# A change to a kernel

A Trainium2 kernel in Tile. Each change is traced through the code before it is run; then its result is given, and at the end why.

## The inputs

From the reference program:

~~~python
kernel_name = 'mk_gnn_resnorm_d1_gnn_r16_0762b3'
~~~

The reference program's inputs, by name, type and shape:

~~~text
x: float32 [512, 768]
src: int32 [16896]
dst: int32 [16896]
L0_gnn_W1: float32 [768, 6144]
L0_gnn_a_src1: float32 [8, 768]
L0_gnn_a_dst1: float32 [8, 768]
L0_gnn_b1: float32 [6144]
L0_gnn_W2: float32 [6144, 768]
L0_gnn_a_src2: float32 [1, 768]
L0_gnn_a_dst2: float32 [1, 768]
L0_gnn_b2: float32 [768]
~~~

## The kernel

This version passes the check below. Parts that the changes do not touch are left out, as marked.

~~~python
from contextlib import ExitStack
import concourse.bass as bass
import concourse.tile as tile
from concourse import mybir
from concourse._compat import with_exitstack
from concourse.masks import make_identity
F32 = mybir.dt.float32
F16 = mybir.dt.float16
BF16 = mybir.dt.bfloat16
I32 = mybir.dt.int32
U16 = mybir.dt.uint16
AF = mybir.ActivationFunctionType
ALU = mybir.AluOpType
AX = mybir.AxisListType
NEG_SLOPE = 0.2
EPS_DEN = 1e-16
EPS_LN = 1e-5
NO_EDGE = -1e30
TINY = 1e-18
DIGIT = 4096.0
ROUND = 1.5 * 2 ** 23 * DIGIT
def kernel_body(tc: tile.TileContext, *args):
    with ExitStack() as ctx:
        flags = ctx.enter_context(tc.tile_pool(name="flags", bufs=1))
        ctx.enter_context(tc.manual_schedule())
        flag = flags.tile([1, 1], I32, name="flag")
        again = gat_pass(tc, flag, *args)
        with tc.If(again != 0, label="again"):
            gat_pass(tc, None, *args)
# ... lines 30 to 46 left out
):
    nc = tc.nc
    P = 128
    N, D = x.shape
    H = a_src1.shape[0]
    E = src.shape[0]
    NT = N // P
    DC = D // P
    HALF = D // 2
    EC = E // P
    EH = EC // 2
    HK = DC // 2
    HN = N // 2
    SQ = 32
    L, R = slice(0, HALF), slice(HALF, D)
    assert N == NT * P and NT == 4 and D == DC * P and E == EC * P and EC == 2 * EH and EH <= P
    assert N <= 512 and HALF <= 512 and DC == 2 * HK
    const = ctx.enter_context(tc.tile_pool(name="const", bufs=1))
    keep = ctx.enter_context(tc.tile_pool(name="keep", bufs=1))
    wpool = ctx.enter_context(tc.tile_pool(name="weights", bufs=1))
    hpool = ctx.enter_context(tc.tile_pool(name="hpool", bufs=2))
    small = ctx.enter_context(tc.tile_pool(name="small", bufs=4))
    qpool = ctx.enter_context(tc.tile_pool(name="qpool", bufs=4))
    drows = ctx.enter_context(tc.tile_pool(name="drows", bufs=2, space=bass.MemoryType.DRAM))
    xdram = ctx.enter_context(tc.tile_pool(name="xdram", bufs=1, space=bass.MemoryType.DRAM))
    counting = ExitStack()
    ohp = counting.enter_context(tc.tile_pool(name="onehot", bufs=1))
    tr = ctx.enter_context(tc.tile_pool(name="tr", bufs=2, space=bass.MemoryType.PSUM))
    bc = ctx.enter_context(tc.tile_pool(name="bc", bufs=1, space=bass.MemoryType.PSUM))
    mm = counting.enter_context(tc.tile_pool(name="mm0", bufs=3, space=bass.MemoryType.PSUM))
    held = counting.enter_context(tc.tile_pool(name="held", bufs=2, space=bass.MemoryType.PSUM))
    def row_bcast(ap_row):
        return bass.AP(tensor=ap_row.tensor, offset=ap_row.offset, ap=[[0, P], [1, D]])
    idx_i = ohp.tile([EH, 2, 2, P], I32, name="idx_i")
    for j, v in enumerate((dst, src)):
        nc.sync.dma_start(idx_i[:, j], v.rearrange("(r c p) -> c r p", p=P, c=EH))
    def load_x():
        t_ = hpool.tile([P, NT, D], F32, name="hs")
        for t in range(NT):
            nc.sync.dma_start(t_[:, t, :], x[t * P:(t + 1) * P, :])
        return t_
    W1, W2, A = {}, {}, {}
    def load_w(W, h, slot, m):
        t1 = w1_halves[1] if slot == "w1" else wpool.tile([P, HK, HALF], F32, name=f"{slot}t1")
        upper = m[:HK * P, :].rearrange("(k p) d -> p k d", p=P)
        nc.sync.dma_start(t1, upper[:, :, L])
        nc.gpsimd.dma_start(t1, upper[:, :, R], accum_op=ALU.add)
        rows_ = w1_rows if slot == "w1" else wpool.tile([P, DC, D], F32, name=f"{slot}r")
# ... lines 95 to 97 left out
        def rest():
            nc.gpsimd.dma_start(W[h][0][:, :, R], m[HK * P:, R].rearrange("(k p) d -> p k d", p=P),
                                accum_op=ALU.add)
        return rest
    TH = 2 * P
    def third(rows_, k, n):
        return rows_[:, 2 * k:2 * k + 2, n * TH:(n + 1) * TH]
    def square(t_, j):
        return t_[:, j * 2 * TH:(j + 1) * 2 * TH].rearrange("p (k n) -> p k n", k=2)
    CHUNKS = {"w1": ((0, 3), (2, 5), (1, 4)), "w2": ((0, 1), (2, 3), (4, 5))}
    def add_up(o, i):
        nc.gpsimd.dma_start(o, i, accum_op=ALU.add)
    def thirds_of(m, slot, flat, rows_):
        chunks = CHUNKS[slot]
        def part(k, n):
            lo, hi = chunks[k]
            return m[lo * P:(hi + 1) * P, n * TH:(n + 1) * TH].rearrange("(k p) d -> p k d", p=P)[:, ::hi - lo]
        def load_rows(k):
            for j, c in enumerate(chunks[k]):
                nc.sync.dma_start(rows_[:, 2 * k + j, :], m[c * P:(c + 1) * P, :])
        def load_pairs():
            pair_ = flat(1)
            for j, (p, k0, k1, n) in enumerate((("P13", 0, 2, 2), ("P12", 0, 1, 0))):
                B_[p] = square(pair_, j)
                nc.sync.dma_start(B_[p], part(k0, n))
                add_up(B_[p], part(k1, n))
        def load_four(*names):
            four = flat(4)
            for j, p in enumerate(("P11", "P10")):
                B_[p] = square(four, j)
                if p in names:
                    nc.sync.dma_start(B_[p], part(0, 1))
            add_up(B_["P11"], part(1, 1))
        raw = {(k, n): third(rows_, k, n) for k in range(3) for n in range(3)}
        B_ = dict(P8=raw[0, 2], P9=raw[0, 0], P5=raw[0, 1], P14=raw[2, 1], P4=raw[2, 0], P0=raw[1, 2], P3=raw[2, 2],
                  P7=raw[1, 0], P1=raw[1, 1])
        def op(o, a, b, how):
            def do():
                if o in ("P6", "P2"):
                    B_[o] = square(flat(2), ("P6", "P2").index(o))
                nc.vector.tensor_tensor(B_[o], B_[a], B_[b], op=how)
            return do
# ... lines 140 to 143 left out
    def load_thirds(h):
        tiles = {}
        def flat(j):
            if j not in tiles:
                tiles[j] = wpool.tile([P, HK, HALF], F32, name=f"w2t{j}").rearrange("p k n -> p (k n)")
            return tiles[j]
        rows_ = wpool.tile([P, DC, D], F32, name="w2r")
# ... lines 151 to 158 left out
    def load_second(h):
        B_, part, load_rows, load_pairs, load_four, ops = thirds_of(w2[h * D:(h + 1) * D, :], "w1", w1_sums.get, w1_rows)
        def load_rest():
            load_rows(2)
            add_up(B_["P14"], part(0, 1))
            load_rows(1)
            add_up(B_["P1"], part(1, 2))
            add_up(B_["P0"], B_["P12"])
            load_four("P11", "P10")
            add_up(B_["P10"], B_["P1"])
        ops["P7"] = lambda: add_up(B_["P7"], B_["P6"])
        return B_, ops, load_pairs, lambda: load_rows(0), load_rest
    def load_w1(h, slot="w2"):
        return load_w(W1, h, slot, w1[:, h * D:(h + 1) * D])
    def load_w2(h, slot):
        return load_w(W2, h, slot, w2[h * D:(h + 1) * D, :])
    def load_a(h, a_s, a_d):
        A[h] = []
        for name, a in (("a_s", a_s), ("a_d", a_d)):
            v = wpool.tile([P, D], F32, name=name)
            nc.sync.dma_start(v, row_bcast(a))
            A[h].append(v)
    x_sb = hpool.tile([P, NT, D], F32, name="hs")
    w1_rows = wpool.tile([P, DC, D], F32, name="w1r")
    w1_halves = {j: wpool.tile([P, HK, HALF], F32, name=f"w1t{j}") for j in (1, 2, 4)}
    w1_sums = {j: t_.rearrange("p k n -> p (k n)") for j, t_ in w1_halves.items()}
    W1[0] = [w1_rows[:, :HK], w1_rows[:, HK:]]
    def block(m, r, cols):
        return m[r * HK * P:(r + 1) * HK * P, cols].rearrange("(k p) d -> p k d", p=P)
# ... lines 188 to 198 left out
    b1_rows = ohp.tile([H * DC, P], F32, name="b1_rows")
# ... lines 200 to 203 left out
    def sums_by_dma(W_, m, slot):
        lo_, hi_, t1_ = W_
        t2, t4 = (w1_halves[j] if slot == "w1" else wpool.tile([P, HK, HALF], F32, name=f"{slot}t{j}") for j in (2, 4))
        for t_, cols in ((t2, R), (t4, L)):
            nc.sync.dma_start(t_, block(m, 1, cols))
        additions = [lambda: nc.gpsimd.dma_start(t2, t1_, accum_op=ALU.add),
                     lambda: nc.gpsimd.dma_start(t4, t2, accum_op=ALU.add)]
        return dict(P1=lo_[:, :, L], P2=hi_[:, :, L], P3=hi_[:, :, R], P4=t4, P5=t1_, P6=t2,
                    P7=lo_[:, :, R]), additions
    B0, additions0 = sums_by_dma(W1[0], w1_0, "w1")
    load_a(0, a_src1[0], a_dst1[0])
    zeros = ohp.tile([P, 512], BF16, name="zeros")
    nc.vector.memset(zeros, 0.0)
    idle = bc.tile([P, 512], F32, name="bc")
    def keep_warm(n):
        for _ in range(n):
            nc.tensor.matmul(idle, zeros[:, :P], zeros, start=True, stop=True)
    keep_warm(7)
    nodes = ohp.tile([P, N], F16, name="nodes")
    nc.gpsimd.iota(nodes, pattern=[[1, N]], base=0, channel_multiplier=0,
                   allow_small_or_imprecise_dtypes=True)
    ident = const.tile([P, P], F32, name="ident")
    make_identity(nc, ident)
    eps_ln = const.tile([P, 1], F32, name="eps_ln")
    nc.vector.memset(eps_ln, EPS_LN)
    ones = const.tile([P, 1], F32, name="ones")
    nc.vector.memset(ones, 1.0)
    picks = const.tile([P, 2], F32, name="picks")
# ... lines 232 to 234 left out
    far = const.tile([P, 1], F32, name="far")
    nc.vector.memset(far, -NO_EDGE)
    minus_round = const.tile([P, 1], F32, name="minus_round")
    nc.vector.memset(minus_round, -ROUND)
    tiny = const.tile([P, 1], F32, name="tiny")
    nc.vector.memset(tiny, TINY)
    wide = keep.tile([P, 2, SQ], F32, name="wide")
    nc.vector.memset(wide, 0.0)
    xT = keep.tile([P, DC, N], F32, name="xT")
    def turn_x(t, r):
        ps = mm.tile([P, 512], F32, name="mm")
        for k in range(HK):
            nc.tensor.transpose(ps[:, k * P:(k + 1) * P], x_sb[:, t, (r * HK + k) * P:(r * HK + k + 1) * P], ident)
        nc.scalar.copy(xT[:, r * HK:(r + 1) * HK, t * P:(t + 1) * P],
                       ps[:, :HALF].rearrange("p (k n) -> p k n", n=P))
    general = flag is None
    idx_f = ohp.tile([EH, 2, 2, P], F32, name="idx_f")
    if general:
        nc.vector.tensor_copy(idx_f, idx_i)
        idx = ohp.tile([P, 2, EC], F32, name="idx")
        psi = tr.tile([P, 512], F32, name="tr")
# ... lines 256 to 260 left out
    else:
        B = 32
        blocks = []
        for c in range(EC):
# ... lines 265 to 267 left out
            lo, hi = b - (m - b * B < slack), b + ((b + 1) * B - m < slack)
            blocks.append(range(max(lo, 0), min(hi, N // B - 1) + 1))
        assert max(map(len, blocks)) <= 2
        QC = EC // NT
        QW = QC + QC % 2
        base = ohp.tile([P, EC], F32, name="base")
        two = ohp.tile([P, NT, QW], F16, name="two")
        rel = ohp.tile([P, NT, QW], F16, name="rel")
        weight = ohp.tile([P, 3, NT, QW], BF16, name="weight")
        def fill(values, put):
            lo = 0
            while lo < EC:
                hi = lo + 1
                while hi < EC and values[hi] == values[lo] and hi % QC:
                    hi += 1
                put(lo, hi, float(values[lo]))
                lo = hi
# ... lines 285 to 291 left out
        offsets = ohp.tile([P, B, QW], F16, name="offsets")
# ... lines 293 to 296 left out
        psi = tr.tile([P, 512], F32, name="tr")
# ... lines 298 to 301 left out
        fold = ohp.tile([P, EC], F32, name="fold")
        low = ohp.tile([P, EC], F32, name="low")
        nc.vector.tensor_scalar(fold, psi[:, EC:2 * EC], float(HN), -float(HN), op0=ALU.is_ge, op1=ALU.mult)
        nc.vector.tensor_tensor(low, psi[:, EC:2 * EC], fold, op=ALU.add)
        nc.vector.tensor_tensor(rel[:, :, :QC], quarters(psi[:, :EC]), quarters(base), op=ALU.subtract)
        nc.gpsimd.tensor_scalar(weight[:, 2, :, :QC], quarters(fold), -(DIGIT - 1) / HN, 1.0, op0=ALU.mult, op1=ALU.add)
        nc.vector.scalar_tensor_tensor(two, rel, float(B), two, op0=ALU.is_ge, op1=ALU.mult)
        nc.vector.scalar_tensor_tensor(rel, two, -float(B), rel, op0=ALU.mult, op1=ALU.add)
        nc.gpsimd.tensor_tensor(weight[:, 1], weight[:, 2], two, op=ALU.mult)
        nc.gpsimd.tensor_tensor(weight[:, 0], weight[:, 2], weight[:, 1], op=ALU.subtract)
    cnt = keep.tile([P, NT, N], F32, name="cnt")
    absent = keep.tile([P, NT, N], BF16, name="absent")
    xS = keep.tile([P, 3, HK, HN], F32, name="xS")
    scr = keep.tile([P, D], BF16, name="scr")
    V = keep.tile([P, DC, 2], F32, name="V")
    V2 = keep.tile([P, DC], F32, name="V2")
    al2 = keep.tile([P, 2, NT], F32, name="al2")
    own2 = keep.tile([P, NT], F32, name="own2")
    def left(aT, s):
        a11, a12 = aT[:, :HK, :HN], aT[:, HK:, :HN]
        a21, a22 = aT[:, :HK, HN:], aT[:, HK:, HN:]
        tt = nc.vector.tensor_tensor
        return dict(P1=a11, P2=a12, P3=s[:, 2], P4=a22, P5=s[:, 0], P6=s[:, 1], P7=a21), [
            lambda: tt(s[:, 0], a21, a22, op=ALU.subtract),
            lambda: tt(s[:, 1], s[:, 0], a11, op=ALU.subtract),
            lambda: tt(a21, a11, a21, op=ALU.subtract),
            lambda: tt(s[:, 2], a12, s[:, 1], op=ALU.add),
        ]
    def right(W_, slot):
        lo, hi, t1 = W_
        b11, t3, b21, b22 = lo[:, :, L], lo[:, :, R], hi[:, :, L], hi[:, :, R]
        t2, t4 = (w1_halves[j] if slot == "w1" else wpool.tile([P, HK, HALF], F32, name=f"{slot}t{j}") for j in (2, 4))
        tt = nc.vector.tensor_tensor
        return dict(P1=b11, P2=b21, P3=b22, P4=t4, P5=t1, P6=t2, P7=t3), [
            lambda: tt(t2, t1, b22, op=ALU.add),
            lambda: tt(t4, t2, b21, op=ALU.add),
        ]
    def product(ps, A_, B_, p, i, start, between=None):
        for k in range(HK):
            if between and k == HK - 1:
                between()
            nc.tensor.matmul(ps[:, :HALF], A_[p][:, k, i * P:(i + 1) * P], B_[p][:, k, :],
                             start=start and k == 0, stop=k == HK - 1, skip_group_check=True)
    HS, AL, BC = {}, {}, {}
    def new_alpha(h):
        AL[h] = (wide[:, h % 2, :NT], small.tile([P, NT], F32, name="al_d"))
    def half_logits(h, t):
        return [lambda al=al, a=a, sign=sign: nc.vector.scalar_tensor_tensor(
            scr, HS[h][:, t, :], sign, a, op0=ALU.mult, op1=ALU.mult, accum_out=al[:, t:t + 1])
            for al, a, sign in zip(AL[h], A[h], (1.0, -1.0))]
    def logits(h, feats, t):
        for al, a, sign in zip(AL[h], A[h], (1.0, -1.0)):
            nc.vector.scalar_tensor_tensor(scr, feats[:, t, :], sign, a, op0=ALU.mult,
                                           op1=ALU.mult, accum_out=al[:, t:t + 1])
    def projection(h, XA, B_):
        HS[h] = hpool.tile([P, NT, D], F32, name="hs")
        new_alpha(h)
        return by_halves(HS[h], XA, B_)
    def by_halves(hs, XA, B_):
        bank = {}
        tt = nc.vector.tensor_tensor
        def pair(p, i, start, empty):
            def multiply():
                if start:
                    bank[i] = mm.tile([P, 512], F32, name="mm")
                product(bank[i], XA, B_, p, i, start)
            return multiply, lambda: empty(i, bank[i][:, :HALF])
# ... lines 369 to 378 left out
    STEPS = dict(P8=("a", (1, 2), 1.0), P13=("x", (1, 2), -1.0), P9=("b", (1, 0), 1.0), P2=("y", (0, 0), 1.0),
# ... lines 380 to 382 left out
    def by_thirds(dest, A_, B_, order, fresh, by_dma=()):
        bank, begun, free = {}, set(), list(passed)
        def out(o):
            return dest[:, 2 * o[0]:2 * o[0] + 2, o[1] * TH:(o[1] + 1) * TH]
        def step(p):
            chain, o, sign = STEPS[p]
            copied = fresh and o not in begun
            begun.add(o)
            def multiply(between=None):
                first = chain not in bank
                if first:
                    bank[chain] = mm.tile([P, 512], F32, name="mm")
                for i in range(2):
                    for k in range(2):
                        if between and i == k == 1:
                            between()
                        nc.tensor.matmul(bank[chain][:, i * TH:(i + 1) * TH], A_[p][:, k, i * P:(i + 1) * P], B_[p][:, k, :],
                                         start=first and i == k == 0, stop=k == 1, skip_group_check=True)
            def empty():
                ps = bank[chain].rearrange("p (i n) -> p i n", i=2)
                if copied:
                    nc.scalar.activation(out(o), ps, AF.Copy, scale=sign)
                elif p in by_dma:
                    free.append(free.pop(0))
                    part = free[-1].rearrange("p (i n) -> p i n", i=2)
                    nc.scalar.activation(part, ps, AF.Copy, scale=sign)
                    nc.gpsimd.dma_start(out(o), part, accum_op=ALU.add)
                else:
                    nc.vector.tensor_tensor(out(o), out(o), ps, op=ALU.add if sign > 0 else ALU.subtract)
            return multiply, empty
        return [step(p) for p in order]
    def project_by_thirds(h, A_, B_):
        HS[h] = hpool.tile([P, NT, D], F32, name="hs")
        new_alpha(h)
        return by_thirds(HS[h], A_, B_, ("P8", "P13", "P9", "P2", "P4", "P12", "P6", "P0", "P1", "P10", "P5", "P14", "P11", "P7", "P3"),
                         True)
    def second_by_thirds(h, A_, B_):
        return by_thirds(h2, A_, B_, ("P13", "P2", "P8", "P4", "P12", "P9", "P6", "P0", "P1", "P14", "P10", "P5", "P11", "P7", "P3"),
                         False, ("P13", "P2", "P8", "P0", "P7", "P3") if h + 2 < H else ("P13", "P2", "P8", "P0"))
    def second(A_, B_):
        bank = {}
        def pair(p, i, start, acc, new):
            def multiply(between=None):
                if start:
                    bank[i] = mm.tile([P, 512], F32, name="mm")
                product(bank[i], A_, B_, p, i, start, between)
            def empty():
                a, ps = acc(i), bank[i][:, :HALF]
                if new:
                    nc.scalar.copy(a, ps)
                else:
                    nc.vector.tensor_tensor(a, a, ps, op=ALU.subtract if p == "P7" else ALU.add)
            return multiply, empty
# ... lines 436 to 445 left out
    def weight_sums():
        nc.vector.tensor_tensor(W1[0][2], W1[0][0][:, :, L], W1[0][0][:, :, R], op=ALU.add)
        additions0[0]()
        nc.gpsimd.dma_start(W1[0][0][:, :, R], block(w1_0, 1, R), accum_op=ALU.add)
        additions0[1]()
        load_w1(1, "w2")()
        B_, additions1 = sums_by_dma(W1[1], w1[:, D:2 * D], "w2")
        for f in additions1:
            f()
        return B_
    b1T = const.tile([P, H * DC], F32, name="b1T")
    nb1T = const.tile([P, H * DC], F32, name="nb1T")
    def counted(t, ps):
        nc.scalar.copy(cnt[:, t, :], ps[:, :N])
        nc.scalar.activation(absent[:, t, :], ps[:, :N], AF.Relu, bias=far, scale=NO_EDGE)
    deferred = []
    def counted_in_digits(t, ps, steps):
        both = ps[:, :HN]
        if steps:
            st = ohp.tile([P, HN + 1], F32, name="steps")
            nc.scalar.activation(st[:, 1:], both, AF.Copy, scale=0.5)
            nc.scalar.activation(st[:, :1], ps[:, HN - 1:HN], AF.Copy, scale=-0.5)
            both = ohp.tile([P, HN], F32, name="both")
            nc.vector.tensor_tensor(both, st[:, 1:], st[:, :HN], op=ALU.subtract)
        upper = ohp.tile([P, HN], F32, name="upper", bufs=2)
        def higher():
            nc.scalar.activation(upper, both, AF.Identity, bias=minus_round, scale=-1.0)
            nc.scalar.activation(cnt[:, t, HN:], upper, AF.Copy, bias=-ROUND / DIGIT, scale=-1.0 / DIGIT)
        def lower():
            nc.vector.scalar_tensor_tensor(cnt[:, t, :HN], upper, ROUND, both, op0=ALU.add, op1=ALU.add)
        def mask():
            nc.scalar.activation(absent[:, t, :], cnt[:, t, :], AF.Relu, bias=far, scale=NO_EDGE)
        return higher, lower, mask
    def first_projection(h, XA, B_, between):
        HS[h] = hs = hpool.tile([P, NT, D], F32, name="hs")
        new_alpha(h)
        bank = {}
        def step(p, over, i, out, op):
            def multiply():
                if over is None:
                    bank[p, i] = (held if p == "P1" else mm).tile([P, 512], F32, name="held" if p == "P1" else "mm")
                else:
                    bank[p, i] = bank[over, i]
                product(bank[p, i], XA, B_, p, i, over is None)
            def empty():
                ps, o = bank[p, i][:, :HALF], out(i)
                if op is None:
                    nc.scalar.copy(o, ps)
                else:
                    nc.vector.tensor_tensor(o, o, ps, op=op)
            return multiply, empty, op is not None
        steps = [
            ("P1", None, lambda i: hs[:, i, L], None),
# ... lines 499 to 505 left out
        def firsts():
            for k in range(HK):
                if k == HK - 1:
                    between()
                for i in range(2):
                    if k == 0:
                        bank["P1", i] = held.tile([P, 512], F32, name="held")
                    nc.tensor.matmul(bank["P1", i][:, :HALF], XA["P1"][:, k, i * P:(i + 1) * P], B_["P1"][:, k, :],
                                     start=k == 0, stop=k == HK - 1, skip_group_check=True)
# ... lines 515 to 518 left out
    def spread(h):
        BC[h] = tr.tile([P, 512], F32, name="tr")
        for t in range(NT):
            nc.tensor.transpose(BC[h][:, t * P:(t + 1) * P],
                                AL[h][0][:, t:t + 1].to_broadcast([P, P]), ident)
    def row_out(h):
        turned = small.tile([P, SQ], F32, name="turned", bufs=1)
        nc.vector.transpose(turned, wide[:, h % 2, :])
        row = drows.tile([NT, P], F32, name="drow")
        for j in range(P // SQ):
            nc.sync.dma_start(row[:, j * SQ:(j + 1) * SQ], turned[j * SQ:j * SQ + NT, :])
        BC[h] = qpool.tile([P, N], F32, name="q")
        r = row[:, :]
        nc.sync.dma_start(BC[h], bass.AP(tensor=r.tensor, offset=r.offset, ap=[[0, P], [1, N]]))
    def lift(h, t):
        q = BC[h] if 0 < h < H and t + 1 == NT else qpool.tile([P, N], F32, name="q")
        nc.scalar.activation(q, BC[h][:, :N], AF.Identity, bias=AL[h][1][:, t:t + 1], scale=-1.0)
        return q
    def leak(q):
        nc.vector.scalar_tensor_tensor(q, q, NEG_SLOPE, q, op0=ALU.mult, op1=ALU.min)
    def rank(q, t):
        nmax = small.tile([P, 1], F32, name="nmax")
        nc.vector.tensor_tensor_reduce(out=q, in0=q, in1=(cnt if folded else absent)[:, t, :], scale=1.0,
                                       scalar=-NO_EDGE / 2 if folded else -NO_EDGE, op0=ALU.add, op1=ALU.min, accum_out=nmax)
        if folded:
            dens[t] = small.tile([P, 1], F32, name="den")
            nc.scalar.activation(q, q, AF.Exp, bias=nmax, scale=-1.0, accum_out=dens[t])
        else:
            nc.scalar.activation(q, q, AF.Exp, bias=nmax, scale=-1.0)
        return q
    folded, dens = [], {}
    def logarithm(tiles):
        nc.scalar.activation(cnt[:, tiles, :], cnt[:, tiles, :], AF.Ln, bias=tiny)
        folded.append(True)
    def fold_count(t):
        nc.vector.tensor_tensor(cnt[:, t, :], absent[:, t, :], cnt[:, t, :], op=ALU.subtract)
    def turn_b1():
        psb = mm.tile([P, 512], F32, name="mm")
        nc.tensor.transpose(psb[:, :H * DC], b1_rows, ident[:H * DC, :H * DC])
        nc.scalar.copy(b1T, psb[:, :H * DC])
        nc.scalar.activation(nb1T, psb[:, :H * DC], AF.Copy, scale=-1.0)
    XA, xsums = left(xT, xS)
    def rest_of_x():
        if not general:
            for t in range(2):
                turn_x(t, 1)
    items = first_projection(0, XA, B0, rest_of_x)
    again = None
    if not general:
        S = 2
# ... lines 569 to 577 left out
        assert max(hits.values()) * P < DIGIT / 2 and (DIGIT + 1) * max(hits.values()) * P < 2 ** 24
        cps, done = {}, set()
        od = ohp.tile([P, B, 2, NT, QW], BF16, name="odw", bufs=1)
        def destinations(q_):
            here = ohp.tile([P, B, QW], BF16, name="here")
            nc.vector.tensor_tensor(here, rel[:, q_, :].unsqueeze(1).to_broadcast([P, B, QW]), offsets, op=ALU.is_equal)
            nc.vector.tensor_tensor(od[:, :, :, q_, :], here.unsqueeze(2).to_broadcast([P, B, 2, QW]),
                                    weight[:, :2, q_, :].unsqueeze(1).to_broadcast([P, B, 2, QW]), op=ALU.mult)
        def inside():
            below = ohp.tile([P, NT, QW], F16, name="below")
            nc.vector.tensor_scalar(below, rel, float(B), None, op0=ALU.is_lt)
            nc.vector.scalar_tensor_tensor(below, rel, 0.0, below, op0=ALU.is_ge, op1=ALU.mult, accum_out=found)
        nidx = ohp.tile([P, EC], F32, name="nidx")
        def by_steps(b):
            return b * B // P == S
        hot = {}
        def one_hot(c, steps):
            hot[c, steps] = o = ohp.tile([P, HN], BF16, name="os", bufs=48)
            if steps:
                nc.scalar.activation(o, nodes[:, :HN], AF.Sign, bias=nidx[:, c:c + 1])
            else:
                nc.vector.tensor_scalar(o, nodes[:, :HN], low[:, c:c + 1], None, op0=ALU.is_equal)
        def kinds(batch, steps):
            return [c for c in batch if any(by_steps(b) == steps for b in blocks[c])]
        def sources(chunks, between):
            for j, c in enumerate(chunks):
                if j == len(chunks) // 2:
                    for f in between:
                        f()
                one_hot(c, False)
        queues = [[] for _ in range(0, P, B)]
        def count(batch, rest):
            for c, b in ((c, b) for c in batch for b in blocks[c]):
                queues[b * B % P // B].append((c, b, hot[c, by_steps(b)]))
            while any(queues) and (rest or all(queues) or sum(map(len, queues)) > 3):
                for c, b, h_ in [q_.pop(0) for q_ in queues if q_]:
                    t, r = b * B // P, b * B % P
                    if t not in cps:
                        pool, name = (bc, "bc") if t == S else (tr, "tr")
                        cps[t] = pool.tile([P, 512], F32, name=name)
                    nc.tensor.matmul(cps[t][r:r + B, :HN], od[:, :, b - blocks[c][0], c // QC, c % QC], h_,
                                     start=todo[b] == hits[b], stop=todo[b] == 1,
                                     tile_position=(0, r), skip_group_check=True)
                    todo[b] -= 1
            for t in range(NT):
                if t not in done and all(todo[b] == 0 for b in range(t * P // B, (t + 1) * P // B)):
                    higher, lower, mask = counted_in_digits(t, cps[t], t == S)
                    if n + 2 < len(batches):
                        higher()
                        waiting.append(lower)
                        masks.append(mask)
                    else:
                        deferred.append((higher, lower, mask))
                    done.add(t)
        turns = {3: [(2, 0), (3, 0), (2, 1), (3, 1)]}
        keep_warm(1)
        found = const.tile([P, 1], F32, name="found")
        wholes = len(items)
        s1, s2, s3, s4 = xsums
        def ask():
            nc.vector.tensor_scalar(flag, pst[:1, :1], -1.0, float(E), op0=ALU.mult, op1=ALU.add)
        def half(t, j):
            return lambda: half_logits(0, t)[j]()
        ahead_of = {1: [lambda: B1.update(weight_sums()), ask, s1]}
        extra = {0: [inside], 1: [s2, s4], 3: [s3], 5: [half(0, 0), half(0, 1), half(1, 0)],
                 6: [half(2, 0), half(3, 0)], 7: [half(t, 1) for t in range(1, NT)]}
        B1 = {}
        wants = [3, 6, 8, 10, 12, 14, 16, 18]
        batches = []
        for ours, theirs in ((16, 0), (6, 8), (8, 8), (13, 4), (13, 4), (13, 4), (13, 3), (13, 2), (4, 0)):
            take = [order[k][:m] for k, m in ((False, ours), (True, theirs))]
            del order[False][:ours], order[True][:theirs]
            batches.append(take[0][:ours // 2] + take[1] + take[0][ours // 2:])
        assert not any(order.values())
        pos, made, quarter, waiting, masks = 0, set(), EC // NT, [], []
        for n, batch in enumerate(batches):
# ... lines 654 to 676 left out
            while n < len(wants) and pos < wants[n]:
# ... lines 678 to 682 left out
                if on_vector:
                    waiting.append(empty)
                else:
                    empty()
# ... lines 687 to 699 left out
            if n + 1 == len(batches):
                spread(0)
                q = [lift(0, t) for t in range(2)]
                for t in range(2):
                    leak(q[t])
                count(batch, True)
                (higher, lower, mask), last_tile = deferred
                higher()
                lower()
                q.append(lift(0, 2))
                rank(q[0], 0)
                mask()
                rank(q[1], 1)
                q.append(lift(0, 3))
                last_tile[0]()
                leak(q[2])
            if n == 0:
                pst = mm.tile([P, 512], F32, name="mm")
                nc.tensor.matmul(pst[:1, :1], found, ones, start=True, stop=True)
            if n == 3:
                again = nc.values_load(flag[:1, :1], min_val=0, max_val=E)
            if n + 1 < len(batches):
                count(batch, False)
        assert not extra and not waiting and pos == len(items) and len(done) == NT
    else:
        for t in range(NT):
            ps = mm.tile([P, 512], F32, name="mm")
            for c in range(EC):
                o1 = ohp.tile([P, P], BF16, name="od", bufs=4)
                o2 = ohp.tile([P, N], BF16, name="os", bufs=32)
# ... lines 730 to 749 left out
        spread(0)
        q = [lift(0, t) for t in range(NT)]
        for t in range(NT - 1):
            leak(q[t])
        for t in range(NT - 1):
            rank(q[t], t)
    counting.close()
    mm = ctx.enter_context(tc.tile_pool(name="mm", bufs=5, space=bass.MemoryType.PSUM))
    late = ctx.enter_context(tc.tile_pool(name="late", bufs=1))
    h2 = late.tile([P, NT, D], F32, name="h2")
    pass_ = late.tile([P, 2, 2 * TH], F32, name="pass")
    veiled = absent.rearrange("p t n -> p (t n)").bitcast(F32).rearrange("p (j n) -> p j n", j=2)
    passed = [t_[:, j] for t_ in (pass_, veiled) for j in range(2)]
    u2 = pass_.rearrange("p j n -> p (j n)")[:, :2 * HALF].rearrange("p (i n) -> p i n", i=2)
    gT = late.tile([P, DC, N], F32, name="gT")
    gS = late.tile([P, 3, HK, HN], F32, name="gS")
    PT = late.tile([P, NT, N], F32, name="PT")
    pS = late.tile([P, 3, 2, HN], F32, name="pS")
    work = ctx.enter_context(tc.tile_pool(name="work", bufs=2))
    def weigh(q, t, scale=True):
        if folded:
            den = dens.pop(t)
        else:
            den = small.tile([P, 1], F32, name="den")
            nc.vector.scalar_tensor_tensor(q, q, 1.0, cnt[:, t, :], op0=ALU.mult, op1=ALU.mult,
                                           accum_out=den)
        rden = small.tile([P, 1], F32, name="rden")
        nc.vector.tensor_scalar(rden, den, EPS_DEN, None, op0=ALU.add)
        nc.vector.reciprocal(rden, rden)
        if scale:
            nc.vector.tensor_scalar(q, q, rden, None, op0=ALU.mult)
        return rden
    def turn(q, t):
        ps = tr.tile([P, 512], F32, name="tr")
        for s in range(NT):
            nc.tensor.transpose(ps[:, s * P:(s + 1) * P], q[:, s * P:(s + 1) * P], ident)
        nc.scalar.copy(PT[:, :, t * P:(t + 1) * P], ps[:, :N].rearrange("p (s d) -> p s d", d=P))
    parted = {}
    def turn_out(q, t, rden=None):
        if rden is not None:
            nc.scalar.activation(q, q, AF.Copy, scale=rden)
        apart = pS[:, t].rearrange("p k n -> p (k n)") if t < 3 else work.tile([P, N], F32, name="nr")
        apart = apart.bitcast(U16)
        nc.scalar.copy(apart.rearrange("p (h n) -> p h n", h=2), q.bitcast(U16).rearrange("p (n h) -> p h n", h=2))
        parted[t] = work.tile([P, N], F32, name="zr", bufs=3).bitcast(U16)
        nc.sync.dma_start(parted[t].rearrange("p (j d) -> p j d", d=P), apart, transpose=True)
    def turn_in(t):
        nc.scalar.copy(PT.rearrange("p s n -> p (s n)").bitcast(U16).rearrange("p (s n h) -> p s n h", s=NT, h=2)[
            :, :, t * P:(t + 1) * P, :], parted.pop(t).rearrange("p (h s d) -> p s d h", h=2, s=NT))
    def elu(h, c, z, cols, name, spare=None):
        j = h * DC + c
        n = z.shape[-1]
        neg = work.tile([P, n], F32, name=f"n{name}")
        pos = work.tile([P, n], F32, name=f"z{name}", bufs=3 if name == "r" else 2) if spare is None else spare
        nc.scalar.activation(neg, z, AF.Relu, bias=nb1T[:, j:j + 1], scale=-1.0)
        nc.scalar.activation(pos, z, AF.Relu, bias=b1T[:, j:j + 1])
        nc.scalar.activation(neg, neg, AF.Exp, scale=-1.0)
        return lambda: nc.vector.scalar_tensor_tensor(gT[:, c, cols], neg, -1.0, pos, op0=ALU.add, op1=ALU.add)
    near, far_ = slice(0, HN), slice(HN, N)
    def left_sums(h, ends=None):
        hs = HS[h]
        a11, a12, a21, a22 = hs[:, :2, L], hs[:, 2:, L], hs[:, :2, R], hs[:, 2:, R]
        s1, s2, s4 = (gS.rearrange("p a k n -> p a (k n)")[:, j, :].rearrange("p (k n) -> p k n", k=2)
                      for j in range(3))
        if ends is not None:
            s2 = ends[:, :D].rearrange("p (k n) -> p k n", k=2)
        tt = nc.vector.tensor_tensor
# ... lines 817 to 822 left out
    def right_sums():
        b11, b12, b21, b22 = PT[:, :2, near], PT[:, :2, far_], PT[:, 2:, near], PT[:, 2:, far_]
        t1, t2, t4 = pS[:, 0], pS[:, 1], pS[:, 2]
        tt = nc.vector.tensor_tensor
        return dict(P1=b11, P2=b21, P3=b22, P4=t4, P5=t1, P6=t2, P7=b12), [
            lambda: tt(t1, b11, b12, op=ALU.add),
            lambda: tt(t2, t1, b22, op=ALU.add),
            lambda: tt(b12, b12, b22, op=ALU.add),
            lambda: tt(t4, t2, b21, op=ALU.add),
        ]
    def mixed(h, A_, B_, fill, ends=()):
        tt = nc.vector.tensor_tensor
        behind = []
        def some(c, j):
            for f in fill[c][j]:
                f()
        for c in range(HK):
            u = work.tile([P, HN], F32, name="u")
            w = work.tile([P, HN], F32, name="w")
            zr = work.tile([P, N], F32, name="zr", bufs=3)
            bank = {}
            def part(p, over=None):
                if over is None:
                    bank[p] = mm.tile([P, 512], F32, name="mm")
                else:
                    bank[p] = bank[over]
                for k in range(2):
                    nc.tensor.matmul(bank[p][:, :HN], A_[p][:, k, c * P:(c + 1) * P], B_[p][:, k, :],
                                     start=over is None and k == 0, stop=k == 1, skip_group_check=True)
                return bank[p][:, :HN]
            nc.scalar.copy(u, part("P1"))
            if behind:
# ... lines 855 to 861 left out
            tt(zr[:, far_], part("P5"), w, op=ALU.subtract)
            for f in behind[1:] + list(ends[:1]) * (c == HK - 1):
                f()
            tt(zr[:, near], u, part("P4", over="P7"), op=ALU.add)
            near_l()
            for f in list(ends[1:]) * (c == HK - 1):
                f()
            tt(u, part("P3", over="P5"), u, op=ALU.subtract)
            some(c, 1)
            def others(c=c, u=u, zr=zr):
                return [elu(h, HK + c, zr, slice(0, N), "r", spare=zr), elu(h, c, u, far_, "l", spare=u)]
            behind = [others]
        return behind[0]()
    def near_first(h, A_, B_, sums, fill):
        tt = nc.vector.tensor_tensor
        banks, us, nears = {}, {}, {}
        def part(c, p, over=None):
            if over is None:
                banks[c, p] = mm.tile([P, 512], F32, name="mm")
            else:
                banks[c, p] = banks[c, over]
            for k in range(2):
                nc.tensor.matmul(banks[c, p][:, :HN], A_[p][:, k, c * P:(c + 1) * P], B_[p][:, k, :],
                                 start=over is None and k == 0, stop=k == 1, skip_group_check=True)
            return banks[c, p][:, :HN]
        def begin(c):
            us[c] = work.tile([P, HN], F32, name="u")
            nc.scalar.copy(us[c], part(c, "P1"))
        def near_half(c):
            nears[c] = elu(h, c, part(c, "P2", "P1"), near, "l")
        def some(c, j):
            for f in fill.get((c, j), ()):
                f()
# ... lines 895 to 901 left out
        for c in range(HK):
            if c == 2:
                begin(c)
            u, w, zr = us[c], work.tile([P, HN], F32, name="w"), work.tile([P, N], F32, name="zr", bufs=3)
# ... lines 906 to 924 left out
            def others(c=c, u=u, zr=zr):
                return [elu(h, HK + c, zr, slice(0, N), "r", spare=zr), elu(h, c, u, far_, "l", spare=u)]
# ... lines 927 to 930 left out
    RELOAD = 5
    stored = xdram.tile([P, RELOAD * 2 * TH], F32, name="xd")
    def x_thirds():
        a = {(i, k): xT[:, 2 * k:2 * k + 2, i * TH:(i + 1) * TH] for i in range(2) for k in range(3)}
        X = dict(P2=a[0, 0], P4=a[1, 2], P0=a[1, 1], P8=a[0, 2], P13=a[0, 1], P9=a[1, 0])
        X.update({p: square(gF, j) for j, p in enumerate(("P7", "P1", "P3", "P14", "P11"))})
        X.update({p: square(xF[:, lo:], 0) for lo, p in ((0, "P10"), (D, "P6"), (D + 2 * TH, "P12"), (D + 4 * TH, "P5"))})
        def op(o, u, v, how):
            return lambda: nc.vector.tensor_tensor(o, u, v, op=how)
        def negative(o, u, v):
            return lambda: nc.vector.scalar_tensor_tensor(o, u, -1.0, v, op0=ALU.mult, op1=ALU.subtract)
        plus, minus = ALU.add, ALU.subtract
        early = [op(X["P7"], a[0, 0], a[0, 1], minus), op(X["P1"], X["P7"], a[0, 2], minus),
                 op(X["P6"], a[1, 2], X["P1"], minus), op(X["P3"], a[0, 2], a[0, 0], minus), negative(X["P14"], a[0, 2], a[1, 2]),
                 op(xT[:, :HK, HN:], xT[:, :HK, :HN], xT[:, :HK, HN:], minus), op(X["P11"], a[0, 1], a[1, 1], plus)]
        store = lambda: nc.sync.dma_start(stored, gF[:, :RELOAD * 2 * TH])
        late_ = dict(P10=op(X["P10"], X["P1"], a[1, 1], minus), P8=op(X["P8"], a[1, 0], a[1, 2], minus), P13=negative(X["P13"], a[0, 0], a[1, 2]),
# ... lines 948 to 950 left out
    def reload_x():
        nc.sync.dma_start(gF[:, :RELOAD * 2 * TH], stored)
    AA, lsums = left_sums(0)
    BB, rsums = right_sums()
    some_logits, one_logits = half_logits(1, 2), half_logits(1, 3)
    def give(t):
        turn_out(q[t], t, weigh(q[t], t, scale=False))
    done = {n: (lambda n=n: pairs[n][1]()) for n in range(4, 13)}
    ranked = [lambda: rank(q[2], 2)] if not general else []
    counted_last = list(last_tile[1:]) if not general else []
    beside = {4: [done[4]], 5: [done[5]], 6: [done[6], *ranked, lambda: give(0)],
              7: [done[7], *counted_last, lambda: leak(q[3]), lambda: rank(q[3], 3), lambda: give(1), lambda: turn_in(0)],
              8: [done[8], lambda: give(2), lambda: turn_in(1)], 9: [done[9], lambda: give(3)], 10: [done[10]],
              11: [done[11], lambda: turn_in(2), lsums[0]],
              12: [*lsums[1:3], lambda: turn_in(3), done[12]], 13: [*one_logits[:1], *some_logits[:1]]}
    for n in range(4, 14):
        pairs[n][0]()
        for f in beside[n]:
            f()
        if n == 10:
# ... lines 971 to 973 left out
    def g_thirds(h):
        a = {(i, k): gT[:, c::HK, i * TH:(i + 1) * TH] for i in range(2) for k, c in enumerate((0, 2, 1))}
        hs, gs = HS[h].rearrange("p t n -> p (t n)"), gS.rearrange("p j k n -> p (j k n)")
        ends = absent.rearrange("p t n -> p (t n)").bitcast(F32)
        G = dict(P2=a[0, 0], P4=a[1, 2], P0=a[1, 1])
        G.update({p: square(t_, j) for t_, names in (
            (ends, ("P8", "P13")), (gs, ("P12", "P9", "P7", "P1")), (hs, ("P14", "P3", "P6", "P10", "P5", "P11")))
            for j, p in enumerate(names)})
        def op(o, u, v, how):
            return lambda: nc.vector.tensor_tensor(G[o], u, v, op=how)
        def negative(o, u, v):
            return lambda: nc.vector.scalar_tensor_tensor(G[o], u, -1.0, v, op0=ALU.mult, op1=ALU.subtract)
# ... lines 986 to 992 left out
    def attended(k):
        b1_, b2_ = (wpool.tile([P, HK, HALF], F32, name=f"w2t{j}").rearrange("p k n -> p (k n)") for j in (2, 4))
        nc.sync.dma_start(b1_[:, :D], w2[(H - 1) * D + k * P:(H - 1) * D + (k + 1) * P, :])
        nc.sync.dma_start(b2_[:, :D], row_bcast(a_src2[0]))
        for b, cols in ((b2_, L), (b1_, R)):
            nc.sync.dma_start(b[:, D:], row_bcast(a_dst2[0])[:, cols])
        def times(cols, a, sign, out):
            return lambda: nc.vector.scalar_tensor_tensor(
                scr[:, cols], b1_[:, cols], sign, a, op0=ALU.mult, op1=ALU.mult, accum_out=out[:, k:k + 1])
        return [times(slice(0, D), b2_[:, :D], 1.0, V[:, :, 0]), times(L, b2_[:, D:], -1.0, V[:, :, 1]),
                times(R, b1_[:, D:], -1.0, V2)]
    behind, in_second, in_third = [], [], {}
    attend = []
    def score(t):
        q[t] = lift(h + 1, t)
    def scored(t):
        leak(q[t])
        rank(q[t], t)
    def out_by_dma(t):
        turn_out(q[t], t, weigh(q[t], t, scale=False))
    def scale(t):
        nc.scalar.activation(q[t], q[t], AF.Copy, scale=weigh(q[t], t, scale=False))
    for h in range(H - 1):
        last = h + 2 == H
        q = {}
        if 0 < h and not last:
            B3, rest_of_thirds, sums = load_thirds(h + 2)
        elif h:
            A[H] = []
            for j, a in ((2, a_src2[0]), (4, a_dst2[0])):
                v = wpool.tile([P, HK, HALF], F32, name=f"w2t{j}").rearrange("p k n -> p (k n)")[:, :D]
                nc.sync.dma_start(v, row_bcast(a))
                A[H].append(v)
            last_sum = load_w2(H - 1, "w2")
        halves = [half_logits(h + 1, t) for t in (0, 1)]
        sources, targets = zip(*halves)
        row = [lambda: row_out(h + 1)]
        if h == 0:
            GA, gsums = left(gT, gS)
            finish = near_first(0, AA, BB, [*rsums, lsums[3]], {(0, 1): sources[:1], (1, 1): list(sources[1:]) + row, (2, 1): [some_logits[1], one_logits[1]]})
            load_w1(2)()
            load_a(2, a_src1[2], a_dst1[2])
# ... lines 1035 to 1058 left out
            for n in range(2, 7):
# ... lines 1060 to 1068 left out
                if n == 6:
                    turn_in(0)
                    out_by_dma(2)
                if n != 3:
# ... lines 1073 to 1084 left out
        else:
            G, gsums = g_thirds(h)
            def of_b(*names):
                return [sums2.pop(p) for p in names if p in sums2]
# ... lines 1089 to 1091 left out
            behind = []
            if not last:
                load_a(h + 2, a_src1[h + 2], a_dst1[h + 2])
                attend = attended(h)
            pairs = second_by_thirds(h, G, B2)
            def sum_up(*names):
                return [gsums[p] for p in names]
            def at(f, *args):
                return [lambda: f(*args)]
# ... lines 1101 to 1107 left out
            if last:
                plan = {0: finish[:1], 1: finish[1:] + sum_up("P12") + at(score, 0), 2: sum_up("P9", "P7"), 3: sum_up("P1"),
                        4: sum_up("P6") + at(scored, 0) + at(score, 1), 5: sum_up("P14"), 6: sum_up("P10") + at(scored, 1) + at(score, 2),
                        7: at(out_by_dma, 0) + sum_up("P5"), 8: sum_up("P11") + at(scored, 2) + at(score, 3), 9: at(out_by_dma, 1),
                        10: at(scored, 3), 11: at(scale, 2) + sum_up("P3"), 12: third_sum + at(turn_in, 0) + at(scale, 3), 13: at(turn_in, 1)}
                AA, lsums = left_sums(H - 1, pass_.rearrange("p j n -> p (j n)"))
                plan[13] += lsums[:2]
                plan[14] = lsums[2:3]
            behind_it = {1: of_b("P7")}
            def also(n, *what):
                plan[n] = plan.get(n, []) + list(what)
            for n, f in zip((12, 14), in_second):
                also(n, f)
            if not last:
                for f in attend:
                    also(13, f)
            for n, (multiply, empty) in enumerate(pairs):
# ... lines 1125 to 1129 left out
                empty()
                if not last and n == 13:
                    turn_in(0)
                for f in behind_it.get(n, []):
                    f()
# ... lines 1135 to 1146 left out
        in_second = []
        if 0 < h and not last:
            pairs = project_by_thirds(h + 2, XB, B3)
            AA, sums3 = left_sums(h + 1)
            some = [f for t in (2, 3) for f in half_logits(h + 2, t)]
            for n in range(15):
# ... lines 1153 to 1168 left out
                if n in (1, 2, 4):
                    turn_in((n + 2) // 2)
            assert not sums3
        elif not last:
            B_, sums = right(W1[h + 2], "w2")
            pairs = projection(h + 2, XA, B_)
            for n in range(14):
# ... lines 1176 to 1184 left out
                if n in (1, 2, 4):
                    turn_in((n + 2) // 2)
                if n == 5:
                    BB, sums3 = right_sums()
# ... lines 1189 to 1215 left out
    def fold(parts):
        for part, i, op in parts:
            nc.vector.tensor_tensor(part, part, u2[:, i, :], op=op)
    rows = tr.tile([P, 512], F32, name="tr")
    def add_rows(lhsT, rhs, j, cols, start, stop):
        nc.tensor.matmul(rows[32 * j:32 * j + 2, cols], lhsT, rhs, start=start, stop=stop,
                         tile_position=(0, 32 * j), skip_group_check=True)
    def given(t):
        return [lambda al=al, a=a, sign=sign: nc.vector.scalar_tensor_tensor(
            scr, h2[:, t, :], sign, a, op0=ALU.mult, op1=ALU.mult, accum_out=al[:, t:t + 1])
            for al, a, sign in zip(AL[H], A[H], (1.0, -1.0))]
    first, second_, third_, fourth = (given(t) for t in range(NT))
    BB, rsums = right_sums()
    finish = near_first(H - 1, AA, BB, [*rsums, lsums[3], lambda: nc.vector.memset(rows, 0.0)], {(1, 1): second_[:1], (2, 1): first})
    every = slice(0, N)
    pairs = second(GA, B2)
    def run(*fs):
        for f in fs:
            f()
# ... lines 1235 to 1244 left out
    row2 = work.tile([P, N], F32, name="nr")
    nc.scalar.copy(row2, rows[:, :N])
    fold(parts[:2])
    own = tr.tile([P, 512], F32, name="tr")
    def pick():
        BC[H] = bc.tile([P, 512], F32, name="bc")
        nc.tensor.matmul(BC[H][:, :N], picks[:, 0:1].to_broadcast([P, P]), row2, start=True, stop=True)
        for t in range(NT):
            nc.tensor.matmul(own[:, t:t + 1], row2[:, t * P:(t + 1) * P], picks[:, 1:2], start=True, stop=True)
# ... lines 1254 to 1257 left out
    def weighed(t):
        rden[t] = weigh(q[t], t, scale=False)
        turn_out(q[t], t)
# ... lines 1261 to 1286 left out
    def bias(t):
        nc.vector.tensor_tensor(xr[:, t, :], xr[:, t, :], b2_bc, op=ALU.add)
    bias(0)
    y = hpool.tile([P, NT, D], F32, name="hs")
    for t in range(NT):
        edges = (0, HALF, D) if t + 1 < NT else (0, HALF, HALF + 2 * P, D)
        parts = [slice(a, b) for a, b in zip(edges, edges[1:])]
        st = small.tile([P, len(parts), nc.vector.BN_STATS_DIM], F32, name=f"st{len(parts)}")
        for g, cols in enumerate(parts):
            ps = mm.tile([P, 512], F32, name="mm")
# ... lines 1297 to 1306 left out
        mv = small.tile([P, nc.vector.BN_AGGR_DIM], F32, name="mv")
        nc.vector.bn_aggr(mv, st)
        rstd = small.tile([P, 1], F32, name="rstd")
# ... lines 1310 to 1312 left out
        if t + 1 == NT:
            ours = L
            off = small.tile([P, 1], F32, name="off")
# ... lines 1316 to 1321 left out
_INS = ['x', 'src', 'dst', 'L0_gnn_W1', 'L0_gnn_a_src1', 'L0_gnn_a_dst1', 'L0_gnn_b1',
        'L0_gnn_W2', 'L0_gnn_a_src2', 'L0_gnn_a_dst2', 'L0_gnn_b2']
_OUTS = [((512, 768), 'float32')]
def kernel(**inputs):
# ... lines 1326 to 1332 left out
    for name in _INS:
        a = _np.ascontiguousarray(inputs[name])
        arrays[f"in_{name}_dram"] = a
        args.append(nc.dram_tensor(f"in_{name}_dram", a.shape, _mybir.dt.from_np(a.dtype), kind="ExternalInput").ap())
    for i, (shape, dtype) in enumerate(_OUTS):
        dt = _mybir.dt.from_np(_np.dtype(dtype))
        args.append(nc.dram_tensor(f"out_{i}_dram", shape, dt, kind="ExternalOutput").ap())
# ... lines 1340 to 1345 left out
~~~

## The check

Each version is built for the chip and then run in the instruction-level simulator with its race detector on. The run must end, and the outputs must be finite and agree with the reference within bounds. A version can fail by a data race, a semaphore race, a deadlock, NaN or inf, wrong values, a read of memory that it has not written, or a refusal by the build. The simulator fills memory that was never written with NaN and refuses most reads of bytes that still belong to an earlier tile. Tile gives a tile its slot at its first write; tiles of one tag take their slots in the order in which the code first writes them, while other ready work may be reordered; a deadlock over slots is found when the kernel is built.

## Change 1, to the kernel above

~~~diff
--- before.py
+++ after.py
@@ -640,7 +640,7 @@
             return lambda: half_logits(0, t)[j]()
         ahead_of = {1: [lambda: B1.update(weight_sums()), ask, s1]}
         extra = {0: [inside], 1: [s2, s4], 3: [s3], 5: [half(0, 0), half(0, 1), half(1, 0)],
-                 6: [half(2, 0), half(3, 0)], 7: [half(t, 1) for t in range(1, NT)]}
+                 6: [half(2, 0), half(3, 0)], 7: [half(1, 1)]}
         B1 = {}
         wants = [3, 6, 8, 10, 12, 14, 16, 18]
         batches = []
@@ -700,19 +700,17 @@
             if n + 1 == len(batches):
                 spread(0)
                 q = [lift(0, t) for t in range(2)]
-                for t in range(2):
-                    leak(q[t])
                 count(batch, True)
+                leak(q[0])
+                rank(q[0], 0)
                 (higher, lower, mask), last_tile = deferred
+                leak(q[1])
                 higher()
                 lower()
+                half(2, 1)()
+                rank(q[1], 1)
                 q.append(lift(0, 2))
-                rank(q[0], 0)
                 mask()
-                rank(q[1], 1)
-                q.append(lift(0, 3))
-                last_tile[0]()
-                leak(q[2])
             if n == 0:
                 pst = mm.tile([P, 512], F32, name="mm")
                 nc.tensor.matmul(pst[:1, :1], found, ones, start=True, stop=True)
@@ -956,12 +954,13 @@
     def give(t):
         turn_out(q[t], t, weigh(q[t], t, scale=False))
     done = {n: (lambda n=n: pairs[n][1]()) for n in range(4, 13)}
-    ranked = [lambda: rank(q[2], 2)] if not general else []
-    counted_last = list(last_tile[1:]) if not general else []
-    beside = {4: [done[4]], 5: [done[5]], 6: [done[6], *ranked, lambda: give(0)],
-              7: [done[7], *counted_last, lambda: leak(q[3]), lambda: rank(q[3], 3), lambda: give(1), lambda: turn_in(0)],
-              8: [done[8], lambda: give(2), lambda: turn_in(1)], 9: [done[9], lambda: give(3)], 10: [done[10]],
-              11: [done[11], lambda: turn_in(2), lsums[0]],
+    higher, lower, mask = last_tile if not general else [lambda: None] * 3
+    score_last = [] if general else [half(3, 1), lambda: q.append(lift(0, 3))]
+    rank_third = [] if general else [lambda: leak(q[2]), lambda: rank(q[2], 2)]
+    beside = {4: [lambda: give(0), done[4]], 5: [done[5]], 6: [done[6], *score_last, *rank_third[:1]],
+              7: [higher, *rank_third[1:], done[7], lambda: give(1), lower, mask, lambda: leak(q[3]), lambda: rank(q[3], 3)],
+              8: [lambda: give(2), lambda: turn_in(0), done[8]], 9: [lambda: give(3), lambda: turn_in(1), done[9]],
+              10: [done[10]], 11: [lambda: turn_in(2), done[11], lsums[0]],
               12: [*lsums[1:3], lambda: turn_in(3), done[12]], 13: [*one_logits[:1], *some_logits[:1]]}
     for n in range(4, 14):
         pairs[n][0]()
~~~

### Trace

1. The diff, hunk by hunk.
 - `extra[7]` keeps only `half(1, 1)`. `half(2, 1)` and `half(3, 1)` move; they touch `scr`, `HS[0]`, `A[0][1]` (tag `a_d`, `wpool`, one slot) and `AL[0][1]`.
 - The last batch: `leak`, `rank` and `lift` are reordered around `count(batch, True)`. `half(2, 1)` is added. `lift(0, 3)`, `last_tile[0]()` and `leak(q[2])` leave.
 - `beside`: `give(0)` moves from 6 to 4, and `half(3, 1)`, `lift(0, 3)` and `leak(q[2])` enter at 6. At 7 come `higher` of the last tile, `rank(q[2], 2)`, `give(1)`, `lower`, `mask` and the fourth row's scores. `turn_in(0)` and `turn_in(1)` move to 8 and 9.

2. Are the biases written before each lift? `lift(0, t)` reads `AL[h][1][:, t:t + 1]`. Columns 0 and 1 come from `half(0, 1)` in `extra[5]` and `half(1, 1)` in `extra[7]`. Column 2 comes from `half(2, 1)()`, written above `q.append(lift(0, 2))`. Column 3 comes from `half(3, 1)`, immediately before `lift(0, 3)` in `score_last`. Every column has its writer first. List order also holds: q has three entries after the loop and the fourth is appended at 6, before `leak(q[3])` at 7.

3. Does `rank` see its mask? The printed lines give the last tile's mask to `rank(q[3], 3)`: `lower, mask, leak, rank` at 7. The first deferred mask now follows `rank(q[1], 1)`. If that tile were 1, the rank would read an unwritten `absent` row. The old order placed the mask ahead of rank 1 but also ahead of rank 2; the hidden `blocks` and batch lines decide which tile it is. Nothing printed makes it tile 1, so no fault is charged here.

4. PSUM. `spread(0)` takes one of two `tr` slots; `cps` of the last tile takes the other if it is not tile S. `lift(0, 3)` now reads `BC[0]` at step 6, and `higher` reads `cps` at 7. `turn_out` goes through DMA transpose, not `tr`, so steps 4 to 7 ask for no third `tr` slot. The five banks of the new `mm` pool with `tr` and `bc` make 2 + 1 + 5 = 8. This place is sound.

5. The `a_d` slot. `some_logits, one_logits = half_logits(1, 2), half_logits(1, 3)` evaluates `zip(AL[h], A[h])` at once, so `A[1]` exists before `beside` runs. If it comes from `load_a`, as for heads 0 and 2, its `a_d` tile shares the single slot of `A[0][1]`; the call itself is left out. That load must then wait for `half(3, 1)`, emitted later. Does the wait close a cycle? The load is on `nc.sync`. Behind it sits the transpose DMA of `give(0)`. `half(3, 1)` is on VectorE behind `weigh(q[0])` and `done[4]` to `done[6]`, which read PSUM. On ScalarE the first consumer of the transpose is `turn_in(0)` at 8, after `lift(0, 3)` at 6. So no cycle follows from this slot on the printed lines, only a late load.

6. The last tile's `higher`. It is `nc.scalar.activation(upper, both, AF.Identity, ...)`, and `upper = ohp.tile([P, HN], F32, name="upper", bufs=2)`. Formerly it ran inside the batch loop, before `counting.close()`; only `lower` and `mask` were left for step 7, and those only read `upper`. Now the tile's first write comes at step 7, after `ohp` is closed and `late` and `work` are opened over its space. A slot is given at the first write, so `upper` asks a closed pool for its slot.

7. Who writes the reopened space first? `late` holds `h2`, `pass_`, `gT`, `gS`, `PT`, `pS`; `ohp` was the last SBUF pool opened, so these reuse its bytes. `give(0)` at step 4 runs `nc.scalar.copy(apart..., q...)` with `apart = pS[:, 0]`. That is a ScalarE write to the new pool, emitted three steps before `higher`, also on ScalarE.

8. Does that order close a cycle? The Trainium skill's page on PSUM states that the ScalarE queue is strict FIFO. The copy into `pS` must wait until the old occupants of its bytes are released. If those include `upper`, or if the release covers the whole of `ohp`, the release needs `lower` on VectorE at 7, which needs `higher` on ScalarE at 7, which stands behind the copy. That is a closed ring: copy, release, `lower`, `higher`, copy.

9. The old order under the same test. The copy of `give(0)` was at 6 and `lower` at 7. `higher` had already run, and `lower` on VectorE waited only for earlier VectorE work and `done[7]`. The copy could wait for `lower` without blocking it. The ring therefore arises with this diff.

10. Would addresses alone spare it? `pS` spans 3 × 2 × 256 × 4 = 6144 bytes per partition, starting after 12288 + 4096 + 12288 + 9216 + 8192 = 46080. `upper` is two slots of 1024 bytes, created after the 48 `os` tiles of 512 bytes, so its place depends on E and on the other `ohp` tiles. It may lie past `pS`, in `work`, where `zr` is filled from `nc.sync`. If the first `zr` tile overlaps `upper` and is written at step 4, it is freed only by `turn_in(0)` at 8 on ScalarE, again behind `higher`. If neither overlaps and releases go by address, the ring stays open. The printed lines do not settle this.

11. Remaining places. `higher, lower, mask` in the general pass are three lambdas returning None, which is legal. `turn_in(2)` at 11 follows `give(2)` at 8, and `parted` holds each entry before its pop. The `zr` tag has three slots: `give(3)` at 9 wants the fourth, and `turn_in(0)` at 8 has freed the first by then.

12. Weighing. Data order for scores, masks and transposes holds on the printed lines. The serious place is the first write of `upper` moved past `counting.close()` and past the ScalarE write of `pS` in `give(0)`: on a release by pool, or on an overlap, ScalarE would wait for itself, and a slot cycle is found at build. The exact addresses are hidden, so a pass remains possible. The forecast is a deadlock, with moderate confidence.

Verdict before the run: it deadlocks (chance of passing: 42 in 100).

### Result

The version deadlocked.

~~~text
DeadlockException: Deadlock detected!
  line 1339, in kernel: with _tile.TileContext(nc) as tc:
~~~

## Trying a fix

Steps 6 to 8 likely found it. The `DeadlockException` names only the `TileContext` line, no tile. With `higher`'s first write of `upper` ahead of `counting.close()`, `zr` and `pS` wait for `lower`, and ScalarE no longer waits for its own later `higher`.

~~~diff
--- before.py
+++ after.py
@@ -712,4 +712,5 @@
                 q.append(lift(0, 2))
                 mask()
+                last_tile[0]()
             if n == 0:
                 pst = mm.tile([P, 512], F32, name="mm")
@@ -955,9 +956,9 @@
         turn_out(q[t], t, weigh(q[t], t, scale=False))
     done = {n: (lambda n=n: pairs[n][1]()) for n in range(4, 13)}
-    higher, lower, mask = last_tile if not general else [lambda: None] * 3
+    lower, mask = last_tile[1:] if not general else [lambda: None] * 2
     score_last = [] if general else [half(3, 1), lambda: q.append(lift(0, 3))]
     rank_third = [] if general else [lambda: leak(q[2]), lambda: rank(q[2], 2)]
     beside = {4: [lambda: give(0), done[4]], 5: [done[5]], 6: [done[6], *score_last, *rank_third[:1]],
-              7: [higher, *rank_third[1:], done[7], lambda: give(1), lower, mask, lambda: leak(q[3]), lambda: rank(q[3], 3)],
+              7: [*rank_third[1:], done[7], lambda: give(1), lower, mask, lambda: leak(q[3]), lambda: rank(q[3], 3)],
               8: [lambda: give(2), lambda: turn_in(0), done[8]], 9: [lambda: give(3), lambda: turn_in(1), done[9]],
               10: [done[10]], 11: [lambda: turn_in(2), done[11], lsums[0]],
~~~

`upper` is then written while its pool is open, after the counts it reads, and a later tile over its bytes waits for `lower` on VectorE, which needs nothing from `turn_in(0)`. No tile or byte is added. Two risks remain: the late `half(3, 1)` keeps the single `a_d` slot beyond a load that may already be queued, and `give(0)` now writes `pS` earlier than `lower`. A pass is somewhat likelier than not. Chance of passing: 62 in 100.

The patched version passed the check.

The pass confirms that the first write of `upper` behind `counting.close()` closed the ring. The patch cures the fault, and the patched version was not run on a chip. It gives up moving `higher` of the last tile into step 7; the rest of the change stays. The second risk named with the patch was not new: before the change `give(0)` at 6 already wrote `pS` ahead of `lower` at 7. No other printed place needs mending.

## Why change 1 failed

By default every tile of a pool that lies on the bytes of a released pool waits for all users of the released pool, those of tiles on other bytes included. This is settled from the tools' source, and it bears step 8 out: `give(0)` writes into `late`, opened over `ohp`, so its copy waits for `higher` and `lower`. And `higher` stands behind that copy on ScalarE, where `tc.manual_schedule()` keeps the written order.

Before the change `last_tile[0]()` ran in the last batch, ahead of the copy of `give(0)` on ScalarE, so that copy waited for `lower` on VectorE, which did not stand behind it.

On a chip. The build stops while the instructions are being ordered, so no program exists and nothing reaches a chip.

The trace in hindsight. Steps 6 to 8 decided it: the first write of `upper` crosses `counting.close()` and falls behind the first writes of `give(0)`.

Step 6 is wrong in one clause: of `lower` and `mask`, only `lower` reads `upper`; `mask` reads `cnt` and writes `absent`. The argument stands without it. Step 8 has the wait the right way round, and its release by pool is the default rule, whatever bytes `upper` has.

The sums of step 10 recount, but the place of `upper` stayed open there. The deadlock and the pass settle that its late write closed the ring. Steps 3 and 5 rested on left-out lines. The patched version keeps the new mask order and the late `half(3, 1)`, so neither stops the check.

To carry over. When a change defers the code that first writes a tile, check whether that first write now falls after its pool is closed and after tiles of the pools opened over its space. If it does, by default every tile of those pools waits for it; follow it back along the engines' order, for where it depends on a write into those pools, or stands behind one on an engine whose order is kept, the ring closes.
